# Patch embedding, attention across images and routed mixture-of-experts feed-forward network

A Trainium2 kernel in raw Bass, and a series of changes to it. Each change is traced through the code, then its result is given.

The kernel embeds 16 by 16 patches of 64 images, attends across the images at each grid place, and then applies a feed-forward layer whose experts are weighted by a router. The first part runs `steps` on every engine over 98 tiles of 128 rows, with the embedding three tiles ahead and the last transpose two tiles behind. After it the router is evaluated once, and `by_use` picks 8 or 16 hidden tiles for an `mlp` that runs over 32 image pairs. The tensor engine writes eight PSUM banks, the scalar and vector engines empty them, the GpSimd engine does elementwise work in SBUF, and the sync queue moves `x`, `h1` and the output. The order between engines comes from counting semaphores; in the loops their targets are computed from the tile or pair number, and elsewhere they are constants.

## The inputs

The reference program's inputs, by name, type and shape:

~~~text
x: float32 [64, 3, 224, 224]
L0_tok_w: float32 [128, 768]
L0_tok_b: float32 [128]
L0_attn_Wq: float32 [512, 128]
L0_attn_Wkv: float32 [1024, 128]
L0_attn_Wo: float32 [128, 512]
L0_ffn_router_w: float32 [11, 128]
L0_ffn_W1: float32 [6, 128, 341]
L0_ffn_b1: float32 [6, 341]
L0_ffn_W2: float32 [6, 341, 128]
L0_ffn_b2: float32 [6, 128]
~~~

## The kernel

This version passes the check below. Parts that the changes do not touch are left out, as marked.

~~~python
import concourse.bass as bass
from concourse import mybir
from contextlib import ExitStack
P = 128
F32 = mybir.dt.float32
F32R = mybir.dt.float32r
U32 = mybir.dt.uint32
I32 = mybir.dt.int32
ALU = mybir.AluOpType
ACT = mybir.ActivationFunctionType
AX = mybir.AxisListType
IMAGES, CHANNELS, SIDE, PATCH = 64, 3, 224, 16
GRID = SIDE // PATCH
PLACES = GRID * GRID
D = 128
K_PATCH = CHANNELS * PATCH * PATCH
KT = K_PATCH // P
ROWS8 = P // PATCH
HEADS, DH = 8, 64
PAIRS = HEADS // 2
EXPERTS, FF, PARTS = 6, 341, 11
FT = -(-EXPERTS * FF // P)
FPAD = FT * P
FEW = EXPERTS // 2
FT_FEW = -(-FEW * FF // P)
EPS = 1e-5
MASKED = -1000000.0
TILES = PLACES * IMAGES // P
HALF_W = GRID // 2
CHUNKS = TILES // HALF_W
BODY = 2 * HALF_W
AHEAD = 3
PACK = AHEAD + 1
BEHIND = 2
START = BEHIND + 1
TURNS = (TILES - PACK - START) // BODY
HALVES = 2
SUMS = GRID - 1
IPAIRS = IMAGES // 2
PT = 2 * PLACES
HP = PLACES // 2
class Tile:
    def __init__(self, turn, k):
        self.turn, self.k = turn, k
    def plus(self, d):
        return Tile(self.turn, self.k + d)
    def count(self, per, extra):
        return self.turn * (per * BODY) + (per * self.k + extra)
    def looped(self):
        return not isinstance(self.turn, int)
    def real(self):
        return self.looped() or 0 <= self.k < TILES
# ... lines 53 to 55 left out
def until(eng, sem, value):
    if not isinstance(value, int) or value > 0:
        eng.wait_ge(sem, value)
def steps(eng, step):
    for n in range(-PACK, START):
        step(Tile(0, n))
    with eng.Fori(0, TURNS) as turn:
        for n in range(START, START + BODY):
            step(Tile(turn, n))
    for n in range(START + TURNS * BODY, TILES + BEHIND):
        step(Tile(0, n))
# ... lines 67 to 71 left out
    def count(self, per, extra):
        return self.turn * (2 * per) + (per * self.k + extra)
    def number(self):
        return self.k if isinstance(self.turn, int) else None
    def first(self):
        return self.number() == 0
    def last(self):
        return self.number() == IPAIRS - 1
def pairs(eng, pair):
    for k in range(2):
        pair(Pair(0, k))
    with eng.Fori(0, (IPAIRS - 4) // 2) as turn:
        for k in range(2, 4):
            pair(Pair(turn, k))
    for k in range(IPAIRS - 2, IPAIRS):
        pair(Pair(0, k))
def build(nc, x, tok_w, tok_b, wq, wkv, wo, router_w, w1, b1, w2, b2, part_w, out):
    h1_dram = nc.dram_tensor("h1_dram", (IMAGES, PLACES, D), F32, kind="Internal").ap()
    ctx = ExitStack()
    with ctx:
        def sb(name, shape, dt=F32, at=ctx):
            return at.enter_context(nc.sbuf_tensor(name, shape, dt))
        def sem(name):
            return ctx.enter_context(nc.semaphore(name))
# ... lines 96 to 103 left out
        routerT = sb("routerT", [P, PARTS])
        part_sb = sb("part_sb", [PARTS, EXPERTS])
        eps = sb("eps", [P, 1])
        onehot = sb("onehot", [EXPERTS, FPAD])
        late_expert = sb("late_expert", [EXPERTS, 1])
        places = sb("places", [IMAGES, PARTS])
        zpart = sb("zpart", [P, IMAGES, SUMS])
        zsum = sb("zsum", [P, IMAGES])
        one = ExitStack()
        xbuf = sb("xbuf", [P, 2, CHANNELS * PATCH, HALF_W * PATCH], at=one)
        patch = sb("patch", [P, 2, CHANNELS * PATCH, PATCH], at=one)
# ... lines 115 to 151 left out
        w1_lo = sb("w1_lo", [P, FPAD], F32R, at=two)
        w2_hi = sb("w2_hi", [P, FT, D], F32R, at=two)
        w2_lo = sb("w2_lo", [P, FT, D], F32R, at=two)
        gate = sb("gate", [IMAGES, 8, 16], at=two)
        gate_idx = sb("gate_idx", [IMAGES, 8], U32, at=two)
        gateT = sb("gateT", [PARTS, IMAGES], at=two)
        ew_raw = sb("ew_raw", [EXPERTS, IMAGES], at=two)
        ew = sb("ew", [EXPERTS, IMAGES], at=two)
        ew_unit = sb("ew_unit", [P, FT, IMAGES], at=two)
        b2w = sb("b2w", [P, IMAGES], at=two)
        late_w = sb("late_w", [1, 2], at=two)
        late_used = sb("late_used", [1, 1], I32, at=two)
        ewp = sb("ewp", [P, 2, FT, 2], at=two)
        b2p = sb("b2p", [P, 2, 2], at=two)
# ... lines 166 to 174 left out
        bank = [ctx.enter_context(nc.psum_tensor(f"bank{i}", [P, 512], F32)) for i in range(8)]
# ... lines 176 to 198 left out
        route_vec, route_pe, route_act, route_pool = \
            sem("route_vec"), sem("route_pe"), sem("route_act"), sem("route_pool")
        w_hi_done, w_lo_done = sem("w_hi_done"), sem("w_lo_done")
        row_summed, second_gate = sem("row_summed"), sem("second_gate")
        zp_hi_done, zp_ready = sem("zp_hi_done"), sem("zp_ready")
        up_ready, gelu_done, gw_hi_done, gw_ready, down_done = \
            sem("up_ready"), sem("gelu_done"), sem("gw_hi_done"), sem("gw_ready"), sem("down_done")
# ... lines 206 to 209 left out
        block = ctx.enter_context(nc.Block())
        def load_x(eng, r, half):
            for a in range(2):
                src = x[:, :, bass.ds((2 * r + a) * PATCH, PATCH), half * HALF_W * PATCH:(half + 1) * HALF_W * PATCH]
                src = src.rearrange("b c y w -> b c y w")
                for c in range(CHANNELS):
                    eng.dma_start(xbuf[a * IMAGES:(a + 1) * IMAGES, half, c * PATCH:(c + 1) * PATCH, :],
                                  src[:, c, :, :]).then_inc(x_in[half], 16)
        X_DMAS = 2 * CHANNELS * 16
        def by_use(eng, mlp):
            used = eng.value_load(late_used[0:1, 0:1], min_val=0, max_val=1)
            with eng.If(used < 1):
                mlp(FT_FEW)
            with eng.Else():
                mlp(FT)
        @block.sync
        def _(sp):
            load_x(sp, 0, 0)
            sp.wait_ge(attn_w_in, 4 * 16)
            load_x(sp, 0, 1)
            def save_h1(m):
                sp.wait_ge(h1_done, m.count(1, 1))
                r2 = m.k // GRID * 2
                w = m.k % GRID
                for a in range(2):
                    place = m.turn * (2 * GRID) + ((r2 + a) * GRID + w)
                    sp.dma_start(h1_dram[:, bass.ds(place, 1), :].rearrange("b o d -> b (o d)"),
                                 h1[a * IMAGES:(a + 1) * IMAGES, m.k % 2, :]).then_inc(h1_saved[m.k % 2], 16)
            def step(n):
                m = n.plus(AHEAD)
                if m.real() and m.k % HALF_W == HALF_W - 1 and (m.looped() or m.k + BODY < TILES):
                    sp.wait_ge(packed, m.count(2, 2))
                    load_x(sp, m.turn + (m.k // BODY + 1), m.k // HALF_W % 2)
                if n.plus(-1).real():
                    save_h1(n.plus(-1))
            steps(sp, step)
            for k in range(2):
                sp.wait_ge(h1_saved[k], 32 * TILES // 2)
            def load_h1(j):
                if j.number() not in (0, 1):
                    sp.wait_ge(o_done, j.count(1, -1))
                for b in range(2):
                    img = j.count(2, b)
                    sp.dma_start(h1_in[:, j.k % 2, 2 * b:2 * b + 2, :],
                                 h1_dram[bass.ds(img, 1), :, :].rearrange("o (p a) d -> (o p) a d", a=2)
                                 ).then_inc(h1_loaded[j.k % 2], 16)
            def save(j):
                sp.wait_ge(o_done, j.count(1, 1))
                for b in range(2):
                    img = j.count(2, b)
                    sp.dma_start(out[bass.ds(img, 1), :, :].rearrange("o (p a) d -> (o p) a d", a=2),
                                 o_sb[:, j.k % 2, 2 * b:2 * b + 2, :]).then_inc(o_saved[j.k % 2], 16)
            def pair(j):
                load_h1(j)
                if not j.first():
                    save(j.plus(-1))
                if j.last():
                    save(j)
            pairs(sp, pair)
            for k in range(2):
                sp.wait_ge(o_saved[k], 32 * IPAIRS // 2)
        @block.gpsimd
        def _(pool):
            pool.memset(ident[:, :], 0.0).then_inc(zeroed, 1)
            pool.memset(mask[:, :, :], 3.0e38).then_inc(zeroed, 1)
            pool.memset(eps[:, :], EPS).then_inc(consts, 1)
            pool.memset(b1_rows[:, :], 0.0).then_inc(zeroed, 1)
            pool.memset(w1_raw[:, EXPERTS * FF:FPAD], 0.0).then_inc(zeroed, 1)
            pool.memset(w2_raw[:, FT - 1, :], 0.0).then_inc(zeroed, 1)
            pool.wait_ge(zeroed, 5)
            pool.affine_select(out=ident[:, :], in_=ident[:, :], compare_op=ALU.not_equal, fill=1.0,
                               base=0, pattern=[[-1, P]], channel_multiplier=1).then_inc(consts, 1)
            for a in range(2):
                pool.wait_ge(consts, 2 + a)
                m = mask[a * IMAGES:(a + 1) * IMAGES, :, :]
                pool.affine_select(out=m, in_=m, compare_op=ALU.is_ge, fill=MASKED, base=0,
                                   pattern=[[0, HEADS], [-1, IMAGES]], channel_multiplier=1).then_inc(consts, 1)
            pool.wait_ge(consts, 4)
            pool.memset(onehot[:, :], 1.0).then_inc(route_pool, 1)
            pool.iota(places[:, :], pattern=[[1, PARTS]], base=0, channel_multiplier=0,
                      allow_small_or_imprecise_dtypes=True).then_inc(route_pool, 1)
            pool.wait_ge(route_pool, 2)
            pool.affine_select(out=onehot[:, :], in_=onehot[:, :], compare_op=ALU.is_ge, fill=0.0, base=0,
                               pattern=[[1, FPAD]], channel_multiplier=-FF).then_inc(route_pool, 1)
            pool.wait_ge(route_pool, 3)
            pool.affine_select(out=onehot[:, :], in_=onehot[:, :], compare_op=ALU.is_ge, fill=0.0, base=FF - 1,
                               pattern=[[-1, FPAD]], channel_multiplier=FF).then_inc(route_pool, 1)
            pool.memset(late_expert[:, :], 1.0).then_inc(route_pool, 1)
            pool.wait_ge(route_pool, 5)
            pool.affine_select(out=late_expert[:, :], in_=late_expert[:, :], compare_op=ALU.is_ge, fill=0.0,
                               base=-FEW, pattern=[[0, 1]], channel_multiplier=1).then_inc(route_pool, 1)
            def step(n):
                b = n.k % 2
                if n.real():
                    pool.wait_ge(max_done, n.count(1, 1))
                    pool.tensor_tensor(sm[:, b, :, :], sm[:, b, :, :],
                                       smax[:, b, :].unsqueeze(2).to_broadcast([P, HEADS, IMAGES]),
                                       ALU.subtract).then_inc(shifted, 1)
                if n.real():
                    pool.wait_ge(inv_done, n.count(1, 1))
                    pool.tensor_tensor(pe_[:, b, :, :], pe_[:, b, :, :],
                                       sinv[:, b, :].unsqueeze(2).to_broadcast([P, HEADS, IMAGES]),
                                       ALU.mult).then_inc(p_ready, 1)
            steps(pool, step)
            pool.wait_ge(z2T_done, TILES)
            for k in range(2):
                pool.wait_ge(h1_saved[k], 32 * TILES // 2)
            pool.wait_ge(w_hi_done, 1)
            pool.tensor_tensor(w1_lo[:, :], w1_raw[:, :], w1_hi[:, :].bitcast(F32), ALU.subtract).then_inc(w_lo_done, 1)
            pool.wait_ge(w_hi_done, 2)
            pool.tensor_tensor(w2_lo[:, :, :], w2_raw[:, :, :], w2_hi[:, :, :].bitcast(F32), ALU.subtract).then_inc(w_lo_done, 1)
            def mlp(tiles):
                def weigh(j, t):
                    pool.wait_ge(gelu_done, j.count(tiles, t + 1))
                    if not (j.first() and t < 4):
                        pool.wait_ge(down_done, j.count(tiles, t - 3))
                    if t == 0:
                        pool.wait_ge(ewp_ready, j.count(1, 1))
                    pool.tensor_tensor(gw_hi[:, t % 4, :].rearrange("p (b s) -> p b s", b=2),
                                       g[:, t % 4, :].rearrange("p (b s) -> p b s", b=2),
                                       ewp[:, j.k % 2, t, :].unsqueeze(2).to_broadcast([P, 2, PLACES]),
                                       ALU.mult).then_inc(gw_hi_done, 1)
                def pair(j):
                    for t in range(tiles):
                        weigh(j, t)
                pairs(pool, pair)
            pool.wait_ge(late_known, 1)
            by_use(pool, mlp)
        @block.scalar
        def _(act):
            act.dma_start(tw_raw[:, :], tok_w).then_inc(tw_in, 16)
            act.dma_start(tok_bias[:, :], tok_b.partition_broadcast(P)).then_inc(bias_in, 16)
            for dst, src in ((wq_raw, wq), (wk_raw, wkv[0:HEADS * DH, :]), (wv_raw, wkv[HEADS * DH:2 * HEADS * DH, :])):
                act.dma_start(dst[:, :, :], src.rearrange("(t p) j -> p t j", p=P)).then_inc(attn_w_in, 16)
            act.dma_start(wo_raw[:, :], wo).then_inc(attn_w_in, 16)
            act.wait_ge(zeroed, 5)
            act.wait_ge(x_in[0], X_DMAS)
            full = (FT - 1) * P
            rest = EXPERTS * FF - full
            act.dma_start(w1_raw[:, 0:EXPERTS * FF].rearrange("p (e f) -> p e f", e=EXPERTS),
                          w1.rearrange("e d f -> d e f")).then_inc(mlp_w_in, 16)
            w2_rows = w2.rearrange("e f d -> (e f) d")
            act.dma_start(w2_raw[:, 0:FT - 1, :], w2_rows[0:full, :].rearrange("(t p) d -> p t d", p=P)).then_inc(mlp_w_in, 16)
            act.dma_start(w2_raw[0:rest, FT - 1, :], w2_rows[full:full + rest, :]).then_inc(mlp_w_in, 16)
            b1_flat = b1.rearrange("e f -> (e f)")
            act.dma_start(b1_rows[0:FT - 1, :], b1_flat[0:full].rearrange("(t p) -> t p", p=P)).then_inc(mlp_w_in, 16)
            act.dma_start(b1_rows[FT - 1:FT, 0:rest], b1_flat[full:full + rest].rearrange("(o p) -> o p", o=1)).then_inc(mlp_w_in, 16)
            act.dma_start(b2_sb[:, :], b2).then_inc(mlp_w_in, 16)
            act.dma_start(router_sb[:, :], router_w).then_inc(mlp_w_in, 16)
            act.dma_start(part_sb[:, :], part_w).then_inc(mlp_w_in, 16)
            nc.scalar.preload_act_table_set("natural_log_exp_and_others")
            for i in range(2):
                act.wait_ge(prep_pe, i + 1)
                act.activation(twT[:, 3 * i:3 * i + 3, :], bank[i][:, 0:3 * P].rearrange("p (k e) -> p k e", e=D),
                               ACT.Copy).then_inc(prep_ev, 1)
            for q in range(2):
                act.wait_ge(prep_pe, 4 + q)
                act.activation(qk_hi[:, q, :, :], bank[4 + q][:, :].rearrange("p (k e) -> p k e", e=D),
                               ACT.Copy, scale=DH ** -0.5).then_inc(prep_hi, 1)
            def guess_rstd(n):
                w = norms(n)
# ... lines 371 to 393 left out
            def step(n):
                emb, nrm, key, prev, last = n.plus(AHEAD), n.plus(2), n.plus(1), n.plus(-1), n.plus(-BEHIND)
                pair_due = n.k % 2 == 1 and key.real()
                if emb.real():
                    take_x(emb, 0)
                if emb.real() and n.k % 2 == 0:
                    take_x(emb, 1)
                if nrm.real() or last.real():
                    guess_rstd(n.plus(-1))
                if n.real():
                    take_vw(n, 0)
                if emb.real() and n.k % 2 == 1:
                    take_x(emb, 1)
                if nrm.real():
                    act.wait_ge(zT_ready, nrm.count(1, 1))
                    act.activation(zT_hi[:, nrm.k % 2, :], y_ps[:, 0:P], ACT.Copy)
                    act.activation(zT[:, nrm.k % HALF_W, :], y_ps[:, 0:P], ACT.Copy).then_inc(zT_done, 1)
                if prev.real():
                    act.wait_ge(pT_ready, prev.count(1, 1))
                    act.activation(pT[:, :, :], t_ps[:, :].rearrange("p (t q) -> p t q", q=P), ACT.Copy).then_inc(pT_done, 1)
                if n.real():
                    act.wait_ge(shifted, n.count(1, 1))
                    act.activation(pe_[:, n.k % 2, :, :], sm[:, n.k % 2, :, :], ACT.Exp).then_inc(exp_done, 1)
                    take_vw(n, 1)
                if pair_due:
                    for i in range(PAIRS):
                        take_kq(key, i)
                if last.real():
                    act.wait_ge(z2T_ready, last.count(1, 1))
                    w0 = last.turn * (2 * GRID) + (last.k // GRID * 2 * GRID + last.k % GRID)
                    for a in range(2):
                        act.activation(z2T[:, :, bass.ds(w0 + a * GRID, 1)].rearrange("p b o -> p (b o)"),
                                       h_ps[:, a * IMAGES:(a + 1) * IMAGES], ACT.Copy).then_inc(z2T_done, 1)
# ... lines 427 to 435 left out
            def mlp(tiles):
                def gelu(j, t):
                    act.wait_ge(up_ready, j.count(tiles, t + 1))
                    if not (j.first() and t < 4):
                        act.wait_ge(gw_ready, j.count(tiles, t - 3))
                    act.activation(g[:, t % 4, :], bank[t % 4][:, 0:PT], ACT.Gelu,
                                   bias=b1_col[:, t:t + 1]).then_inc(gelu_done, 1)
                def split_z(j):
                    until(act, up_ready, j.count(tiles, -tiles))
                    act.activation(zp_hi[:, j.k % 2, :],
                                   z2T[:, bass.ds(j.count(2, 0), 2), :].rearrange("p b t -> p (b t)"),
                                   ACT.Copy).then_inc(zp_hi_done, 1)
                def take_y(j):
                    act.wait_ge(down_done, j.count(tiles, tiles))
                    if not j.first():
                        act.wait_ge(o_ready, j.count(1, 0))
                    for b in range(2):
                        act.activation(yT[:, j.k % 2, b * PLACES:(b + 1) * PLACES],
                                       bank[4 + j.k % 2][:, b * PLACES:(b + 1) * PLACES], ACT.Identity,
                                       bias=b2p[:, j.k % 2, b:b + 1]).then_inc(yT_done, 1)
                def pair(j):
                    for t in range(tiles):
                        gelu(j, t)
                        if t == 1 and not j.last():
                            split_z(j.plus(1))
                        if t == 3 and not j.first():
                            take_y(j.plus(-1))
                    if j.last():
                        take_y(j)
                pairs(act, pair)
            act.activation(zp_hi[:, 0, :], z2T[:, 0:2, :].rearrange("p b t -> p (b t)"), ACT.Copy).then_inc(zp_hi_done, 1)
            act.wait_ge(route_vec, 19)
            act.wait_ge(late_known, 1)
            act.wait_ge(prep_ev, 9)
            by_use(act, mlp)
        @block.tensor
        def _(pe):
# ... lines 473 to 478 left out
            for i in range(2):
                for k in range(3):
                    mm = pe.transpose(bank[i][:, k * P:(k + 1) * P], tw_raw[:, (3 * i + k) * P:(3 * i + k + 1) * P], ident[:, :])
                mm.then_inc(prep_pe, 1)
            pe.wait_ge(attn_w_in, 4 * 16)
            for t in range(PAIRS):
                mm = pe.transpose(bank[2][:, t * P:(t + 1) * P], wo_raw[:, t * P:(t + 1) * P], ident[:, :])
            mm.then_inc(prep_pe, 1)
            for q in range(2):
                for t in range(PAIRS):
                    r = slice(q * DH, (q + 1) * DH)
                    mm = pe.matmul(bank[4 + q][:, t * P:(t + 1) * P], wk_raw[r, t, :], wq_raw[r, t, :], start=True, stop=True)
                mm.then_inc(prep_pe, 1)
            pe.wait_ge(prep_ev, 5)
            for q in range(2):
                for t in range(PAIRS):
                    r = slice(q * DH, (q + 1) * DH)
                    mm = pe.matmul(bank[6 + q][:, t * P:(t + 1) * P], wv_raw[r, t, :], woT[r, t, :], start=True, stop=True)
                mm.then_inc(prep_pe, 1)
            pe.wait_ge(prep_ev, 7)
            def turn_x(m, h):
                pe.wait_ge(packed, m.count(2, h + 1))
                until(pe, xT_done, m.count(2, h - 1))
                for k in range(3):
                    row = (3 * h + k) * ROWS8
                    mm = pe.transpose(xT_ps[h][:, k * P:(k + 1) * P],
                                      patch[:, m.k % 2, row:row + ROWS8, :].rearrange("p r c -> p (r c)"), ident[:, :])
                mm.then_inc(xT_ready, 1)
            def project(m, h):
                pe.wait_ge(xT_done, m.count(2, h + 1))
                if h == 0:
                    until(pe, h0_done, m.count(1, 0))
                    until(pe, z2T_done, m.count(2, -2 * 5))
                for k in range(h * KT // 2, (h + 1) * KT // 2):
                    mm = pe.matmul(h_ps[:, 0:D], xT[:, h, k % 3, :], twT[:, k, :], start=(k == 0), stop=(k == KT - 1))
                if h == 1:
                    mm.then_inc(proj_ready, 1)
            def turn_z(m):
                pe.wait_ge(z_ready, m.count(1, 1))
                until(pe, h1_done, m.count(1, -3))
                pe.transpose(y_ps[:, 0:P], z[:, m.k % 2, :], ident[:, :]).then_inc(zT_ready, 1)
# ... lines 520 to 532 left out
            def values(n, a):
                if n.k % 2 == 0:
                    pe.wait_ge(kq_done, n.count(2, a + 3))
                else:
                    pe.wait_ge(vw_done, n.count(2, a - 1))
                lhs = zT[:, n.k % HALF_W, a * IMAGES:(a + 1) * IMAGES]
                for q in range(2):
                    mm = pe.matmul(wide[a][q * IMAGES:(q + 1) * IMAGES, :], lhs, vo[:, q, :, :], start=True, stop=True)
                mm.then_inc(vw_ready, 1)
# ... lines 542 to 548 left out
            def turn_p(m):
                pe.wait_ge(p_ready, m.count(1, 1))
                until(pe, pT_done, m.count(1, 0))
                for t in range(PAIRS):
                    mm = pe.transpose(t_ps[:, t * P:(t + 1) * P], pe_[:, m.k % 2, 2 * t:2 * t + 2, :].rearrange("p h k -> p (h k)"), ident[:, :])
                mm.then_inc(pT_ready, 1)
# ... lines 555 to 567 left out
            def turn_z2(m):
                pe.wait_ge(z2_ready, m.count(1, 1))
                h0_seen = m.count(1, 6) if m.looped() else min(m.k + 6, TILES)
                pe.wait_ge(h0_done, h0_seen)
                pe.transpose(h_ps[:, 0:P], z2[:, m.k % 2, :], ident[:, :]).then_inc(z2T_ready, 1)
            def step(n):
                emb, nrm, key, prev, last = n.plus(AHEAD), n.plus(2), n.plus(1), n.plus(-1), n.plus(-BEHIND)
                if emb.real():
                    turn_x(emb, 0)
                if emb.real() and n.k % 2 == 0:
                    turn_x(emb, 1)
                if n.real():
                    scores(n)
                    values(n, 0)
                if emb.real() and n.k % 2 == 1:
                    turn_x(emb, 1)
                if n.real():
                    values(n, 1)
                if prev.real():
                    turn_p(prev)
                if nrm.real():
                    turn_z(nrm)
                if emb.real():
                    project(emb, 0)
                if emb.real():
                    project(emb, 1)
                pair_due = n.k % 2 == 1 and key.real()
                if pair_due:
                    keys(key, 0)
                if prev.real():
                    mix(prev, 0)
                if pair_due:
                    keys(key, 1)
                if prev.real():
                    mix(prev, 1)
                if pair_due:
                    keys(key, 2)
                    keys(key, 3)
                if last.real():
                    turn_z2(last)
            steps(pe, step)
            pe.wait_ge(mlp_w_in, 8 * 16)
            pe.wait_ge(vw_done, 2 * TILES)
            pe.transpose(bank[3][:, 0:FT], b1_rows[:, :], ident[0:FT, 0:FT])
            pe.transpose(bank[3][:, 64:64 + PARTS], router_sb[:, :], ident[0:PARTS, 0:PARTS]).then_inc(prep_pe, 1)
            pe.wait_ge(prep_ev, 9)
            pe.wait_ge(route_vec, 1)
            pe.wait_ge(z2T_done, 2 * TILES)
            pe.matmul(bank[6][0:IMAGES, 0:PARTS], zsum[:, :], routerT[:, :], start=True, stop=True).then_inc(route_pe, 1)
            pe.wait_ge(route_vec, 13)
            pe.transpose(bank[6][0:PARTS, 0:IMAGES], gate[:, 7, 0:PARTS], ident[0:IMAGES, 0:IMAGES]).then_inc(route_pe, 1)
            pe.wait_ge(route_vec, 14)
            pe.matmul(bank[6][0:EXPERTS, 0:IMAGES], part_sb[:, :], gateT[:, :], start=True, stop=True).then_inc(route_pe, 1)
            pe.wait_ge(route_vec, 16)
            pe.wait_ge(route_pool, 6)
            pe.matmul(bank[7][0:1, 0:IMAGES], late_expert[:, :], ew[:, :], start=True, stop=True).then_inc(route_pe, 1)
            for t in range(FT):
                mm = pe.matmul(bank[4 + t // 8][:, t % 8 * IMAGES:(t % 8 + 1) * IMAGES], onehot[:, t * P:(t + 1) * P],
                               ew[:, :], start=True, stop=True)
            pe.matmul(bank[6][:, 0:IMAGES], b2_sb[:, :], ew[:, :], start=True, stop=True).then_inc(route_pe, 1)
            pe.wait_ge(w_lo_done, 2)
            def mlp(tiles):
                def up(j, t):
                    if t == 0:
                        pe.wait_ge(zp_ready, j.count(1, 1))
                    if not (j.first() and t < 4):
                        pe.wait_ge(gelu_done, j.count(tiles, t - 3))
                    f = slice(t * P, (t + 1) * P)
                    mm3(bank[t % 4][:, 0:PT], w1_hi[:, f], w1_lo[:, f], zp_hi[:, j.k % 2, :], zp_lo[:, j.k % 2, :],
                        True, True).then_inc(up_ready, 1)
                def down(j, t):
                    pe.wait_ge(gw_ready, j.count(tiles, t + 1))
                    if t == 0 and j.number() not in (0, 1):
                        pe.wait_ge(yT_done, j.count(2, -2))
                    mm = mm3(bank[4 + j.k % 2][:, 0:PT], w2_hi[:, t, :], w2_lo[:, t, :], gw_hi[:, t % 4, :],
                             gw_lo[:, t % 4, :], t == 0, t == tiles - 1)
                    mm.then_inc(down_done, 1)
                    return mm
                def turn_y(j):
                    pe.wait_ge(yT_done, j.count(2, 2))
                    if not j.first():
                        pe.wait_ge(o_done, j.count(1, 0))
                    for b in range(2):
                        for a in range(2):
                            c = 2 * b + a
                            mm = pe.transpose(bank[6][0:HP, c * D:(c + 1) * D],
                                              yT[:, j.k % 2, b * PLACES + a:(b + 1) * PLACES:2], ident[:, :])
                    mm.then_inc(o_ready, 1)
                lead = 3
                for t in range(lead):
                    up(Pair(0, 0), t)
                def pair(j):
                    for t in range(tiles):
                        if t + lead < tiles:
                            up(j, t + lead)
                        elif not j.last():
                            up(j.plus(1), t + lead - tiles)
                        down(j, t)
                        if t == 5 and not j.first():
                            turn_y(j.plus(-1))
                    if j.last():
                        turn_y(j)
                pairs(pe, pair)
            pe.wait_ge(route_vec, 19)
            pe.wait_ge(late_known, 1)
            by_use(pe, mlp)
        @block.vector
        def _(dve):
            dve.wait_ge(prep_pe, 3)
            dve.tensor_copy(woT[:, :, :], bank[2][:, :].rearrange("p (t f) -> p t f", f=D)).then_inc(prep_ev, 1)
            for q in range(2):
                dve.wait_ge(prep_hi, 1 + q)
                dve.scalar_tensor_tensor(out=qk_lo[:, q, :, :], in0=bank[4 + q][:, :].rearrange("p (k e) -> p k e", e=D),
                                         scalar=DH ** -0.5, in1=qk_hi[:, q, :, :].bitcast(F32), op0=ALU.mult,
                                         op1=ALU.subtract).then_inc(prep_ev, 1)
            for q in range(2):
                dve.wait_ge(prep_pe, 6 + q)
                dve.tensor_copy(vo[:, q, :, :], bank[6 + q][:, :].rearrange("p (t f) -> p t f", f=D)).then_inc(prep_ev, 1)
            dve.wait_ge(bias_in, 16)
            dve.wait_ge(consts, 4)
            def newton_step(n):
                w = norms(n)
                y = guess[:, w, :]
                dve.wait_ge(guess_done, n.count(1, AHEAD + 1))
                dve.scalar_tensor_tensor(out=newt[:, w, 0, :], in0=moments[:, w, 1:2], scalar=EPS, in1=y,
                                         op0=ALU.add, op1=ALU.mult).then_inc(newton, 1)
                dve.wait_ge(newton, n.count(3, 3 * AHEAD + 1))
                dve.scalar_tensor_tensor(out=newt[:, w, 1, :], in0=newt[:, w, 0, :], scalar=-0.5, in1=y,
                                         op0=ALU.mult, op1=ALU.mult).then_inc(newton, 1)
                dve.wait_ge(newton, n.count(3, 3 * AHEAD + 2))
                dve.scalar_tensor_tensor(out=rstd[:, w, :], in0=newt[:, w, 1, :], scalar=1.5, in1=y,
                                         op0=ALU.add, op1=ALU.mult).then_inc(newton, 1)
                dve.wait_ge(newton, n.count(3, 3 * AHEAD + 3))
            def norm_apply(which, src, dst, done):
                dve.tensor_scalar(dst, src, moments[:, which, 0:1], rstd[:, which, 0:1], ALU.subtract, ALU.mult).then_inc(done, 1)
            def pack(m, h):
                c, w = m.k // HALF_W % 2, m.k % HALF_W
# ... lines 705 to 710 left out
            def step(n):
# ... lines 712 to 743 left out
                if prev.real():
                    dve.wait_ge(pv_ready, prev.count(1, 1))
                    until(dve, h1_saved[prev.k % 2], prev.turn * (16 * BODY) + 32 * (prev.k // 2))
                    dve.tensor_tensor(h1[:, prev.k % 2, :], y_ps[:, 0:D], h0[:, prev.k % HALF_W, :], ALU.add).then_inc(h1_done, 1)
                    dve.wait_ge(h1_done, prev.count(1, 1))
                    dve.bn_stats(stats[:, 1, :], h1[:, prev.k % 2, :]).then_inc(stats_done[1], 1)
# ... lines 750 to 757 left out
                        mom = dve.bn_aggr(moments[:, which, :], stats[:, which, :])
                if emb.real() or prev.real():
                    mom.then_inc(moments_done, 1)
            def sum_row(c):
                span = slice(c * GRID, PLACES if c == SUMS - 1 else (c + 1) * GRID)
                return dve.tensor_reduce(zpart[:, :, c], z2T[:, :, span], AX.X, ALU.add)
            def step_and_sum(n):
                step(n)
                c = n.k - START - TURNS * BODY
                if not n.looped() and 0 <= c < SUMS - 1:
                    dve.wait_ge(z2T_done, 2 * GRID // 2 * (c // 2 + 1) * 2)
                    sum_row(c).then_inc(row_summed, 1)
            steps(dve, step_and_sum)
            rv = [0]
            def link(ins):
                rv[0] += 1
                ins.then_inc(route_vec, 1)
            dve.wait_ge(prep_pe, 8)
            dve.tensor_copy(b1_col[:, :], bank[3][:, 0:FT]).then_inc(prep_ev, 1)
            dve.tensor_copy(routerT[:, :], bank[3][:, 64:64 + PARTS]).then_inc(prep_ev, 1)
            dve.wait_ge(z2T_done, 2 * TILES)
            dve.wait_ge(p_ready, TILES)
            dve.wait_ge(h1_saved[0], 32 * TILES // 2)
            dve.wait_ge(h1_saved[1], 32 * TILES // 2)
            sum_row(SUMS - 1).then_inc(row_summed, 1)
            dve.wait_ge(row_summed, SUMS)
            link(dve.tensor_reduce(zsum[:, :], zpart[:, :, :], AX.X, ALU.add))
            dve.wait_ge(route_pe, 1)
            link(dve.tensor_scalar(gate[:, 0, 0:PARTS], bank[6][0:IMAGES, 0:PARTS], 1.0 / PLACES, None, ALU.mult))
            dve.wait_ge(route_vec, 2)
            link(dve.tensor_reduce(gate[:, 2, 8:9], gate[:, 0, 0:PARTS], AX.X, ALU.max, negate=True))
            dve.wait_ge(route_act, 1)
            link(dve.tensor_reduce(gate[:, 2, 9:10], gate[:, 1, 0:PARTS], AX.X, ALU.add))
            dve.wait_ge(route_vec, 4)
            link(dve.reciprocal(gate[:, 2, 10:11], gate[:, 2, 9:10]))
            dve.wait_ge(route_vec, 5)
            link(dve.tensor_scalar(gate[:, 3, 0:PARTS], gate[:, 1, 0:PARTS], gate[:, 2, 10:11], None, ALU.mult))
            dve.wait_ge(route_vec, 6)
            link(dve.max(gate[:, 4, 0:8], gate[:, 3, 0:PARTS]))
            dve.wait_ge(route_vec, 7)
            link(dve.max_index(gate_idx[:, :], gate[:, 4, 0:8], gate[:, 3, 0:PARTS]))
            link(dve.tensor_tensor(gate[:, 2, 11:12], gate[:, 4, 0:1], gate[:, 4, 1:2], ALU.add))
            dve.wait_ge(route_vec, 9)
            link(dve.reciprocal(gate[:, 2, 12:13], gate[:, 2, 11:12]))
            link(dve.tensor_copy(gate[:, 2, 14:16], gate_idx[:, 0:2]))
            dve.wait_ge(route_vec, 11)
            dve.wait_ge(route_pool, 2)
            link(dve.tensor_scalar(gate[:, 5, 0:PARTS], places[:, :], gate[:, 2, 14:15], gate[:, 4, 0:1], ALU.is_equal, ALU.mult))
            dve.tensor_scalar(gate[:, 6, 0:PARTS], places[:, :], gate[:, 2, 15:16], gate[:, 4, 1:2],
                              ALU.is_equal, ALU.mult).then_inc(second_gate, 1)
            dve.wait_ge(route_vec, 12)
            dve.wait_ge(second_gate, 1)
            dve.tensor_tensor(gate[:, 7, 0:PARTS], gate[:, 5, 0:PARTS], gate[:, 6, 0:PARTS], ALU.add).then_inc(second_gate, 1)
            dve.wait_ge(second_gate, 2)
            link(dve.tensor_scalar(gate[:, 7, 0:PARTS], gate[:, 7, 0:PARTS], gate[:, 2, 12:13], None, ALU.mult))
            dve.wait_ge(route_pe, 2)
            link(dve.tensor_copy(gateT[:, :], bank[6][0:PARTS, 0:IMAGES]))
            dve.wait_ge(route_pe, 3)
            link(dve.tensor_copy(ew_raw[:, :], bank[6][0:EXPERTS, 0:IMAGES]))
            dve.wait_ge(route_vec, 15)
            link(dve.scalar_tensor_tensor(out=ew[:, :], in0=ew_raw[:, :], scalar=1e-6, in1=ew_raw[:, :],
                                          op0=ALU.is_gt, op1=ALU.mult))
            dve.wait_ge(route_pe, 4)
            dve.tensor_reduce(late_w[:, 0:1], bank[7][0:1, 0:IMAGES], AX.X, ALU.add).then_inc(late_vec, 1)
            dve.wait_ge(late_vec, 1)
            dve.tensor_scalar(late_used[:, :], late_w[:, 0:1], 0.0, None, ALU.is_gt).then_inc(late_known, 1)
            dve.wait_ge(route_pe, 5)
            for i in range(2):
                link(dve.tensor_copy(ew_unit[:, 8 * i:8 * i + 8, :],
                                     bank[4 + i][:, :].rearrange("p (t b) -> p t b", b=IMAGES)))
            link(dve.tensor_copy(b2w[:, :], bank[6][:, 0:IMAGES]))
            dve.wait_ge(route_vec, 19)
            def weights_of(j):
                img = j.count(2, 0)
                dve.tensor_copy(b2p[:, j.k % 2, :], b2w[:, bass.ds(img, 2)])
                dve.tensor_copy(ewp[:, j.k % 2, :, :], ew_unit[:, :, bass.ds(img, 2)]).then_inc(ewp_ready, 1)
            def split_z(j):
                b = j.k % 2
                src = z2T[:, bass.ds(j.count(2, 0), 2), :].rearrange("p b t -> p (b t)")
                dve.wait_ge(zp_hi_done, j.count(1, 1))
                dve.tensor_tensor(zp_lo[:, b, :], src, zp_hi[:, b, :].bitcast(F32), ALU.subtract).then_inc(zp_ready, 1)
            def add_h1(j):
                dve.wait_ge(o_ready, j.count(1, 1))
# ... lines 841 to 843 left out
                dve.tensor_tensor(o_sb[:, j.k % 2, :, :], bank[6][0:HP, :].rearrange("p (c d) -> p c d", d=D),
                                  h1_in[:, j.k % 2, :, :], ALU.add).then_inc(o_done, 1)
            def mlp(tiles):
                def weigh(j, t):
                    dve.wait_ge(gw_hi_done, j.count(tiles, t + 1))
                    if not (j.first() and t < 4):
                        dve.wait_ge(down_done, j.count(tiles, t - 3))
                    if t == 0:
                        dve.wait_ge(ewp_ready, j.count(1, 1))
                    for b in range(2):
                        s = slice(b * PLACES, (b + 1) * PLACES)
                        lo = dve.scalar_tensor_tensor(out=gw_lo[:, t % 4, s], in0=g[:, t % 4, s],
                                                      scalar=ewp[:, j.k % 2, t, b:b + 1],
                                                      in1=gw_hi[:, t % 4, s].bitcast(F32), op0=ALU.mult,
                                                      op1=ALU.subtract)
                    lo.then_inc(gw_ready, 1)
                def pair(j):
                    for t in range(tiles):
                        weigh(j, t)
                        if t == 2 and not j.last():
                            split_z(j.plus(1))
                        if t == 4 and not j.last():
                            weights_of(j.plus(1))
                        if t == 6 and not j.first():
                            add_h1(j.plus(-1))
                    if j.last():
                        add_h1(j)
                pairs(dve, pair)
            split_z(Pair(0, 0))
            weights_of(Pair(0, 0))
            by_use(dve, mlp)
_INS = ['x', 'L0_tok_w', 'L0_tok_b', 'L0_attn_Wq', 'L0_attn_Wkv', 'L0_attn_Wo', 'L0_ffn_router_w', 'L0_ffn_W1',
        'L0_ffn_b1', 'L0_ffn_W2', 'L0_ffn_b2']
_PARTITIONS = [(6,), (5, 1), (4, 2), (4, 1, 1), (3, 3), (3, 2, 1), (3, 1, 1, 1), (2, 2, 2), (2, 2, 1, 1),
               (2, 1, 1, 1, 1), (1, 1, 1, 1, 1, 1)]
def kernel(**inputs):
# ... lines 880 to 885 left out
    for name in _INS:
        a = _np.ascontiguousarray(inputs[name])
        arrays[f"in_{name}"] = a
        args.append(nc.dram_tensor(f"in_{name}", a.shape, _mybir.dt.from_np(a.dtype), kind="ExternalInput").ap())
# ... lines 890 to 894 left out
    args.append(nc.dram_tensor("in_part_w", table.shape, F32, kind="ExternalInput").ap())
    out = nc.dram_tensor("out_0", (IMAGES, PLACES, D), F32, kind="ExternalOutput").ap()
# ... lines 897 to 900 left out
~~~

## The check

Each version is built for the chip and then run in the instruction-level simulator with its race detector on. The run must end, and the outputs must be finite and agree with the reference within bounds. A version can fail by a data race (a PSUM bank conflict among them), a semaphore race, a deadlock, NaN or inf, wrong values, a read of memory that it has not written, or a refusal by the build. The simulator fills memory that was never written with NaN and refuses most reads of bytes that still belong to an earlier tile.

## Change 1, to the kernel above

~~~diff
--- before.py
+++ after.py
@@ -343,7 +343,6 @@
                 act.dma_start(dst[:, :, :], src.rearrange("(t p) j -> p t j", p=P)).then_inc(attn_w_in, 16)
             act.dma_start(wo_raw[:, :], wo).then_inc(attn_w_in, 16)
             act.wait_ge(zeroed, 5)
-            act.wait_ge(x_in[0], X_DMAS)
             full = (FT - 1) * P
             rest = EXPERTS * FF - full
             act.dma_start(w1_raw[:, 0:EXPERTS * FF].rearrange("p (e f) -> p e f", e=EXPERTS),
@@ -466,7 +465,6 @@
             act.activation(zp_hi[:, 0, :], z2T[:, 0:2, :].rearrange("p b t -> p (b t)"), ACT.Copy).then_inc(zp_hi_done, 1)
             act.wait_ge(route_vec, 19)
             act.wait_ge(late_known, 1)
-            act.wait_ge(prep_ev, 9)
             by_use(act, mlp)
         @block.tensor
         def _(pe):
@@ -495,7 +493,10 @@
                     r = slice(q * DH, (q + 1) * DH)
                     mm = pe.matmul(bank[6 + q][:, t * P:(t + 1) * P], wv_raw[r, t, :], woT[r, t, :], start=True, stop=True)
                 mm.then_inc(prep_pe, 1)
-            pe.wait_ge(prep_ev, 7)
+            pe.wait_ge(mlp_w_in, 8 * 16)
+            pe.transpose(bank[3][:, 0:FT], b1_rows[:, :], ident[0:FT, 0:FT])
+            pe.transpose(bank[3][:, 64:64 + PARTS], router_sb[:, :], ident[0:PARTS, 0:PARTS]).then_inc(prep_pe, 1)
+            pe.wait_ge(prep_ev, 9)
             def turn_x(m, h):
                 pe.wait_ge(packed, m.count(2, h + 1))
                 until(pe, xT_done, m.count(2, h - 1))
@@ -765,7 +766,7 @@
                 step(n)
                 c = n.k - START - TURNS * BODY
                 if not n.looped() and 0 <= c < SUMS - 1:
-                    dve.wait_ge(z2T_done, 2 * GRID // 2 * (c // 2 + 1) * 2)
+                    dve.wait_ge(z2T_done, 2 * BODY * (c // 2 + 1))
                     sum_row(c).then_inc(row_summed, 1)
             steps(dve, step_and_sum)
             rv = [0]
~~~

The change issues the `b1_rows` and `router_sb` transposes in the tensor engine's prologue, drops two waits on the scalar engine, and respells a `z2T_done` count. Two things are to be checked: whether the vector copies that bring `prep_ev` to 9 can run before the tensor engine enters `steps`, and whether `b1_col` is written before the first `gelu` reads it.

Before the tensor engine's new `pe.wait_ge(prep_ev, 9)`, `prep_ev` is raised twice by the scalar engine's `twT` copies, once by the `woT` copy, twice by the `qk_lo` subtractions and twice by the `vo` copies. That makes 7. The eighth and ninth increments belong to the copies into `b1_col` and `routerT`, which the diff leaves after `steps(dve, step_and_sum)`.

Inside that loop, at step 87 where `c` is 0, the vector engine waits for `z2T_done` of 28. The scalar engine raises `z2T_done` after `z2T_ready`, which only `turn_z2` raises, and `turn_z2` runs inside the tensor engine's own `steps`. So the tensor engine stands before its loop with 7 of 9, the vector engine cannot leave its loop without the tensor engine, and the two missing copies stand behind that loop. The circle is closed.

For `b1_col`, the wait for 9 still precedes the matmul that raises `route_pe` to 1. The vector engine needs that on its way to `route_vec` 19, which the scalar engine awaits before `gelu`. That order would hold, but the program never gets there.

Verdict: it deadlocks.

Result: the version deadlocked.

~~~text
DeadlockException: Deadlock detected!
simulate(): machine quiescent with 25 timeline(s) still parked — deadlock:
  core 0 I-1327: parked on SemWait { wait: SyncWait { sync_type: semaphore, id: 112, ant_name: Some("xT_ready"), wait_mode: sem_ge_imm, wait_value: Some(1), wait_reg: None }, receive_overhead_ns: 8 }
  core 0 I-1329: parked on DeviceAcquire { device: Engine { engine: Activation, component: WAIT_STAGE }, role: OTHER, parts: DeviceParts { mask: 65535, mode: 0 } }
  core 0 I-1331: parked on DeviceAcquire { device: Engine { engine: Activation, component: WAIT_STAGE }, role: OTHER, parts: DeviceParts { mask: 65535, mode: 0 } }
  core 0 I-3130: parked on SemWait { wait: SyncWait { sync_type: semaphore, id: 109, ant_name: Some("prep_ev"), wait_mode: sem_ge_imm, wait_value: Some(9), wait_reg: None }, receive_overhead_ns: 12 }
[cut]
~~~

## Change 2, to the kernel above

This one passes the check and is taken as given; a later change starts from it.

~~~diff
--- before.py
+++ after.py
@@ -765,7 +765,7 @@
                 step(n)
                 c = n.k - START - TURNS * BODY
                 if not n.looped() and 0 <= c < SUMS - 1:
-                    dve.wait_ge(z2T_done, 2 * GRID // 2 * (c // 2 + 1) * 2)
+                    dve.wait_ge(z2T_done, 2 * BODY * (c // 2 + 1))
                     sum_row(c).then_inc(row_summed, 1)
             steps(dve, step_and_sum)
             rv = [0]
~~~

## Change 3, to the kernel above

~~~diff
--- before.py
+++ after.py
@@ -585,10 +585,12 @@
                     values(n, 1)
                 if prev.real():
                     turn_p(prev)
-                if nrm.real():
+                if nrm.real() and n.k % 2 == 1:
                     turn_z(nrm)
                 if emb.real():
                     project(emb, 0)
+                if nrm.real() and n.k % 2 == 0:
+                    turn_z(nrm)
                 if emb.real():
                     project(emb, 1)
                 pair_due = n.k % 2 == 1 and key.real()
~~~

The change moves `turn_z(nrm)` on even steps from before `project(emb, 0)` to between the two halves of the projection. Two things are to be checked: whether the sum that `project` holds open in `h_ps` is unaffected by the transpose into `y_ps`, and whether every wait in `project(emb, 0)` can be met before `turn_z` raises `zT_ready`.

`project` issues six matmuls into `h_ps[:, 0:D]`, three per half, with `start=(k == 0)`. `turn_z` transposes into `y_ps[:, 0:P]`. Both are addressed from column 0, and `project` never waits for `zT_done`, so the passing kernel already writes one while the scalar engine may read the other. They are therefore different banks of the eight. The Trainium skill's page "PSUM — Partial Sum Buffer" says written bits are cleared only in the bank written, so the second half still accumulates.

On even step n, `project(emb, 0)` needs `xT_done` 2n+7, given by `take_x(emb, 0)`, which the scalar engine calls ahead of its `zT_ready` wait. It needs `z2T_done` 2n-4, which covers tiles up to n-3, transposed and copied in step n-1. It needs `h0_done` n+3, which `turn_z2` in step n-1 already awaited as `last.count(1, 6)`. Steps -2, 0 and 2 have no `turn_z2` in the step before them, but there `h0_done` n+3 is for tile n+2, projected in step n-1, and `turn_z` itself awaits `z_ready` for that same embedded tile, so no new need arises. None depends on this step's transpose, and `turn_z` still precedes `project(emb, 1)`.

Verdict: it passes the check.

Result: the version passed the check.

## Change 4, on top of change 2

~~~diff
--- before.py
+++ after.py
@@ -199,7 +199,7 @@
         route_vec, route_pe, route_act, route_pool = \
             sem("route_vec"), sem("route_pe"), sem("route_act"), sem("route_pool")
         w_hi_done, w_lo_done = sem("w_hi_done"), sem("w_lo_done")
-        row_summed, second_gate = sem("row_summed"), sem("second_gate")
+        row_summed, second_gate, unit_weights_done = sem("row_summed"), sem("second_gate"), sem("unit_weights_done")
         zp_hi_done, zp_ready = sem("zp_hi_done"), sem("zp_ready")
         up_ready, gelu_done, gw_hi_done, gw_ready, down_done = \
             sem("up_ready"), sem("gelu_done"), sem("gw_hi_done"), sem("gw_ready"), sem("down_done")
@@ -217,6 +217,7 @@
                                   src[:, c, :, :]).then_inc(x_in[half], 16)
         X_DMAS = 2 * CHANNELS * 16
         def by_use(eng, mlp):
+            eng.wait_ge(late_known, 1)
             used = eng.value_load(late_used[0:1, 0:1], min_val=0, max_val=1)
             with eng.If(used < 1):
                 mlp(FT_FEW)
@@ -224,9 +225,25 @@
                 mlp(FT)
         @block.sync
         def _(sp):
+            for dst, src in ((wq_raw, wq), (wk_raw, wkv[0:HEADS * DH, :]), (wv_raw, wkv[HEADS * DH:2 * HEADS * DH, :])):
+                sp.dma_start(dst[:, :, :], src.rearrange("(t p) j -> p t j", p=P)).then_inc(attn_w_in, 16)
+            sp.dma_start(wo_raw[:, :], wo).then_inc(attn_w_in, 16)
             load_x(sp, 0, 0)
-            sp.wait_ge(attn_w_in, 4 * 16)
             load_x(sp, 0, 1)
+            sp.wait_ge(zeroed, 5)
+            full = (FT - 1) * P
+            rest = EXPERTS * FF - full
+            sp.dma_start(w1_raw[:, 0:EXPERTS * FF].rearrange("p (e f) -> p e f", e=EXPERTS),
+                          w1.rearrange("e d f -> d e f")).then_inc(mlp_w_in, 16)
+            w2_rows = w2.rearrange("e f d -> (e f) d")
+            sp.dma_start(w2_raw[:, 0:FT - 1, :], w2_rows[0:full, :].rearrange("(t p) d -> p t d", p=P)).then_inc(mlp_w_in, 16)
+            sp.dma_start(w2_raw[0:rest, FT - 1, :], w2_rows[full:full + rest, :]).then_inc(mlp_w_in, 16)
+            b1_flat = b1.rearrange("e f -> (e f)")
+            sp.dma_start(b1_rows[0:FT - 1, :], b1_flat[0:full].rearrange("(t p) -> t p", p=P)).then_inc(mlp_w_in, 16)
+            sp.dma_start(b1_rows[FT - 1:FT, 0:rest], b1_flat[full:full + rest].rearrange("(o p) -> o p", o=1)).then_inc(mlp_w_in, 16)
+            sp.dma_start(b2_sb[:, :], b2).then_inc(mlp_w_in, 16)
+            sp.dma_start(router_sb[:, :], router_w).then_inc(mlp_w_in, 16)
+            sp.dma_start(part_sb[:, :], part_w).then_inc(mlp_w_in, 16)
             def save_h1(m):
                 sp.wait_ge(h1_done, m.count(1, 1))
                 r2 = m.k // GRID * 2
@@ -333,30 +350,11 @@
                     for t in range(tiles):
                         weigh(j, t)
                 pairs(pool, pair)
-            pool.wait_ge(late_known, 1)
             by_use(pool, mlp)
         @block.scalar
         def _(act):
             act.dma_start(tw_raw[:, :], tok_w).then_inc(tw_in, 16)
             act.dma_start(tok_bias[:, :], tok_b.partition_broadcast(P)).then_inc(bias_in, 16)
-            for dst, src in ((wq_raw, wq), (wk_raw, wkv[0:HEADS * DH, :]), (wv_raw, wkv[HEADS * DH:2 * HEADS * DH, :])):
-                act.dma_start(dst[:, :, :], src.rearrange("(t p) j -> p t j", p=P)).then_inc(attn_w_in, 16)
-            act.dma_start(wo_raw[:, :], wo).then_inc(attn_w_in, 16)
-            act.wait_ge(zeroed, 5)
-            act.wait_ge(x_in[0], X_DMAS)
-            full = (FT - 1) * P
-            rest = EXPERTS * FF - full
-            act.dma_start(w1_raw[:, 0:EXPERTS * FF].rearrange("p (e f) -> p e f", e=EXPERTS),
-                          w1.rearrange("e d f -> d e f")).then_inc(mlp_w_in, 16)
-            w2_rows = w2.rearrange("e f d -> (e f) d")
-            act.dma_start(w2_raw[:, 0:FT - 1, :], w2_rows[0:full, :].rearrange("(t p) d -> p t d", p=P)).then_inc(mlp_w_in, 16)
-            act.dma_start(w2_raw[0:rest, FT - 1, :], w2_rows[full:full + rest, :]).then_inc(mlp_w_in, 16)
-            b1_flat = b1.rearrange("e f -> (e f)")
-            act.dma_start(b1_rows[0:FT - 1, :], b1_flat[0:full].rearrange("(t p) -> t p", p=P)).then_inc(mlp_w_in, 16)
-            act.dma_start(b1_rows[FT - 1:FT, 0:rest], b1_flat[full:full + rest].rearrange("(o p) -> o p", o=1)).then_inc(mlp_w_in, 16)
-            act.dma_start(b2_sb[:, :], b2).then_inc(mlp_w_in, 16)
-            act.dma_start(router_sb[:, :], router_w).then_inc(mlp_w_in, 16)
-            act.dma_start(part_sb[:, :], part_w).then_inc(mlp_w_in, 16)
             nc.scalar.preload_act_table_set("natural_log_exp_and_others")
             for i in range(2):
                 act.wait_ge(prep_pe, i + 1)
@@ -464,8 +462,6 @@
                         take_y(j)
                 pairs(act, pair)
             act.activation(zp_hi[:, 0, :], z2T[:, 0:2, :].rearrange("p b t -> p (b t)"), ACT.Copy).then_inc(zp_hi_done, 1)
-            act.wait_ge(route_vec, 19)
-            act.wait_ge(late_known, 1)
             act.wait_ge(prep_ev, 9)
             by_use(act, mlp)
         @block.tensor
@@ -621,11 +617,6 @@
             pe.wait_ge(route_vec, 16)
             pe.wait_ge(route_pool, 6)
             pe.matmul(bank[7][0:1, 0:IMAGES], late_expert[:, :], ew[:, :], start=True, stop=True).then_inc(route_pe, 1)
-            for t in range(FT):
-                mm = pe.matmul(bank[4 + t // 8][:, t % 8 * IMAGES:(t % 8 + 1) * IMAGES], onehot[:, t * P:(t + 1) * P],
-                               ew[:, :], start=True, stop=True)
-            pe.matmul(bank[6][:, 0:IMAGES], b2_sb[:, :], ew[:, :], start=True, stop=True).then_inc(route_pe, 1)
-            pe.wait_ge(w_lo_done, 2)
             def mlp(tiles):
                 def up(j, t):
                     if t == 0:
@@ -656,6 +647,11 @@
                 lead = 3
                 for t in range(lead):
                     up(Pair(0, 0), t)
+                for t in range(tiles):
+                    mm = pe.matmul(bank[4 + t // 8][:, t % 8 * IMAGES:(t % 8 + 1) * IMAGES],
+                                   onehot[:, t * P:(t + 1) * P], ew[:, :], start=True, stop=True)
+                pe.matmul(bank[6][:, 0:IMAGES], b2_sb[:, :], ew[:, :], start=True, stop=True).then_inc(route_pe, 1)
+                pe.wait_ge(w_lo_done, 2)
                 def pair(j):
                     for t in range(tiles):
                         if t + lead < tiles:
@@ -668,8 +664,7 @@
                     if j.last():
                         turn_y(j)
                 pairs(pe, pair)
-            pe.wait_ge(route_vec, 19)
-            pe.wait_ge(late_known, 1)
+            pe.wait_ge(w_lo_done, 1)
             by_use(pe, mlp)
         @block.vector
         def _(dve):
~~~

The change moves the attention and MLP weight loads to the sync queue, puts the `late_known` wait in `by_use`, and issues the `onehot` and `b2_sb` matmuls inside `mlp`, after the leading `up` calls. Two things are to be checked: whether `zp_ready` can be raised before `route_pe` reaches 5, and whether the `ew_unit` copies read only valid columns when `tiles` is `FT_FEW`.

`route_pe` is raised by the `zsum` matmul, the `gate` transpose, the `part_sb` matmul, the `late_expert` matmul and, fifth, the `b2_sb` matmul. The fifth now stands inside `mlp`, after `up(Pair(0, 0), t)` for three values of `t`. At `t == 0`, `up` waits for `zp_ready` of 1. Only the vector engine's `split_z` raises `zp_ready`, and its first call, `split_z(Pair(0, 0))`, still follows `dve.wait_ge(route_pe, 5)` and `dve.wait_ge(route_vec, 19)`.

`late_known` needs only `route_pe` 4, so the tensor engine does enter `mlp`. It then stops in the first `up` with `zp_ready` at 0, while the vector engine stops with `route_pe` at 4. Each holds the other's missing increment. The scalar engine's first `gelu` waits for `up_ready` and the sync queue's first `save` for `o_done`, so both stay behind them.

With `FT_FEW` of 8, the `onehot` matmuls fill all 512 columns of `bank[4]` and none of `bank[5]`. The copies would put old values in units 8 to 15 of `ew_unit`, but `weigh` reads only units 0 to 7. Those copies are never reached: the program deadlocks.

Verdict: it deadlocks.

Result: the version deadlocked.

~~~text
DeadlockException: Deadlock detected!
simulate(): machine quiescent with 50 timeline(s) still parked — deadlock:
  core 0 I-2426: parked on SemWait { wait: SyncWait { sync_type: semaphore, id: 158, ant_name: Some("up_ready"), wait_mode: sem_ge_imm, wait_value: Some(1), wait_reg: None }, receive_overhead_ns: 8 }
  core 0 I-2428: parked on DeviceAcquire { device: Engine { engine: Activation, component: WAIT_STAGE }, role: OTHER, parts: DeviceParts { mask: 65535, mode: 0 } }
  core 0 I-2429: parked on DeviceAcquire { device: Engine { engine: Activation, component: WAIT_STAGE }, role: OTHER, parts: DeviceParts { mask: 65535, mode: 0 } }
  core 0 I-2431: parked on DeviceAcquire { device: Engine { engine: Activation, component: WAIT_STAGE }, role: OTHER, parts: DeviceParts { mask: 65535, mode: 0 } }
[cut]
~~~
